# A change to a kernel

A Trainium2 kernel in Tile for eight cores. Each change is traced through the code before it is run; then its result is given, and at the end why.

## The reference

~~~python
import numpy as np
import jax
import jax.numpy as jnp
def _softmax(x, axis=-1):
    return jax.nn.softmax(x, axis=axis)
def _gelu(x):
    return jax.nn.gelu(x, approximate=True)
def _silu(x):
    return jax.nn.silu(x)
def _sigmoid(x):
    return jax.nn.sigmoid(x)
def _layernorm(x, axis=-1, eps=1e-05):
    m = jnp.mean(x, axis=axis, keepdims=True)
    v = jnp.var(x, axis=axis, keepdims=True)
    return (x - m) / jnp.sqrt(v + eps)
def _scatter_add(tgt, idx, src, axis=0):
    return tgt.at[idx].add(src)
def _segment_sum(src, seg, n):
    return jax.ops.segment_sum(src, seg, n)
kernel_name = 'mk_adj_ffn_d1_adj_r2_ceccd5'
def setup_float32(seed: int=0):
    np.random.seed(seed)
    _w = jnp.asarray
    def _rec_inputs():
        import jax
        import jax.numpy as jnp
        _gk = jax.random.key(0)
        x = -0.0002928 + 1 * jax.random.normal(jax.random.fold_in(_gk, 1), (16, 512, 128), jnp.float32)
        _a = jax.random.bernoulli(jax.random.fold_in(_gk, 2), 0.03125, (16, 512, 512))
        _a = jnp.logical_or(_a, jnp.swapaxes(_a, -1, -2))
        _a = jnp.logical_or(_a, jnp.eye(512, dtype=bool))
        _af = _a.astype(jnp.float32)
        _af = _af * jax.random.uniform(jax.random.fold_in(_gk, 3), (16, 512, 512), jnp.float32, 0.05, 1)
        adj = _af
        return (x, adj)
    x, adj = _rec_inputs()
    def _L0_gnn_setup():
        import jax, jax.numpy as jnp
        import numpy as np
        key = jax.random.key(0)
        k1, k2, k3, k4 = jax.random.split(key, 4)
        B, N, F_in, F_out = (8, 1024, 128, 128)
        x = jax.random.normal(k1, (B, N, F_in), dtype=jnp.float32)
        adj = jax.random.uniform(k2, (B, N, N), dtype=jnp.float32)
        stdv = 1.0 / np.sqrt(F_out)
        weight = jax.random.uniform(k3, (F_in, F_out), dtype=jnp.float32, minval=-stdv, maxval=stdv)
        bias = jax.random.uniform(k4, (F_out,), dtype=jnp.float32, minval=-stdv, maxval=stdv)
        return {'x': x, 'adj': adj, 'weight': weight, 'bias': bias}
    _L0_gnn_all = _L0_gnn_setup()
    _L0_gnn_in = {k: v for k, v in _L0_gnn_all.items() if k in ('weight', 'bias')}
    del _L0_gnn_all
    def _L0_ffn_setup():
        import jax, jax.numpy as jnp
        import numpy as np
        TOP_K = 2
        LN_EPS = 1e-05
        key = jax.random.key(0)
        ks = jax.random.split(key, 8)
        B, S, D, E, H = (16, 512, 128, 8, 512)
        x = jax.random.normal(ks[0], (B, S, D), dtype=jnp.float32)
        Wr = jax.random.normal(ks[1], (D, E), dtype=jnp.float32) * 0.1
        br = jnp.zeros((E,), dtype=jnp.float32)
        ln_g = jnp.ones((E, D), dtype=jnp.float32)
        ln_b = jnp.zeros((E, D), dtype=jnp.float32)
        W1 = jax.random.normal(ks[2], (E, D, H), dtype=jnp.float32) * (1.0 / np.sqrt(D))
        b1 = jnp.zeros((E, H), dtype=jnp.float32)
        W2 = jax.random.normal(ks[3], (E, H, D), dtype=jnp.float32) * (1.0 / np.sqrt(H))
        b2 = jnp.zeros((E, D), dtype=jnp.float32)
        return {'x': x, 'Wr': Wr, 'br': br, 'ln_g': ln_g, 'ln_b': ln_b, 'W1': W1, 'b1': b1, 'W2': W2, 'b2': b2}
    _L0_ffn_all = _L0_ffn_setup()
    _L0_ffn_in = {k: v for k, v in _L0_ffn_all.items() if k in ('Wr', 'br', 'ln_g', 'ln_b', 'W1', 'b1', 'W2', 'b2')}
    del _L0_ffn_all
    return {'x': x, 'adj': adj, 'L0_gnn_weight': _L0_gnn_in['weight'], 'L0_gnn_bias': _L0_gnn_in['bias'], 'L0_ffn_Wr': _L0_ffn_in['Wr'], 'L0_ffn_br': _L0_ffn_in['br'], 'L0_ffn_ln_g': _L0_ffn_in['ln_g'], 'L0_ffn_ln_b': _L0_ffn_in['ln_b'], 'L0_ffn_W1': _L0_ffn_in['W1'], 'L0_ffn_b1': _L0_ffn_in['b1'], 'L0_ffn_W2': _L0_ffn_in['W2'], 'L0_ffn_b2': _L0_ffn_in['b2']}
def reference_float32(x, adj, L0_gnn_weight, L0_gnn_bias, L0_ffn_Wr, L0_ffn_br, L0_ffn_ln_g, L0_ffn_ln_b, L0_ffn_W1, L0_ffn_b1, L0_ffn_W2, L0_ffn_b2):
    import jax
    import jax.numpy as jnp
    def _L0_gnn_ref(x, adj, weight, bias):
        import jax, jax.numpy as jnp
        import numpy as np
        support = jnp.einsum('bni,io->bno', x, weight)
        out = jnp.einsum('bnm,bmo->bno', adj, support)
        return out + bias
    def _L0_ffn_ref(x, Wr, br, ln_g, ln_b, W1, b1, W2, b2):
        import jax, jax.numpy as jnp
        import numpy as np
        TOP_K = 2
        LN_EPS = 1e-05
        B, S, D = x.shape
        N = B * S
        xt = x.reshape(N, D)
        logits = xt @ Wr + br
        probs = jax.nn.softmax(logits, axis=-1)
        top_p, top_idx = jax.lax.top_k(probs, TOP_K)
        weights = top_p / top_p.sum(axis=-1, keepdims=True)
        mu = xt.mean(axis=-1, keepdims=True)
        var = ((xt - mu) ** 2).mean(axis=-1, keepdims=True)
        xn = (xt - mu) * jax.lax.rsqrt(var + LN_EPS)
        xe = xn[None, :, :] * ln_g[:, None, :] + ln_b[:, None, :]
        h = jax.nn.gelu(jnp.einsum('end,edh->enh', xe, W1) + b1[:, None, :], approximate=False)
        y = jnp.einsum('enh,ehd->end', h, W2) + b2[:, None, :]
        y_tok = jnp.transpose(y, (1, 0, 2))
        sel = jnp.take_along_axis(y_tok, top_idx[:, :, None], axis=1)
        out = (weights[:, :, None] * sel).sum(axis=1)
        return out.reshape(B, S, D)
    x = x + _L0_gnn_ref(_layernorm(x, axis=-1), adj, L0_gnn_weight, L0_gnn_bias)
    x = x + _L0_ffn_ref(_layernorm(x, axis=-1), L0_ffn_Wr, L0_ffn_br, L0_ffn_ln_g, L0_ffn_ln_b, L0_ffn_W1, L0_ffn_b1, L0_ffn_W2, L0_ffn_b2)
    return x
_drawn_inputs = setup_float32
def setup_float32(seed=0):
    import zlib
    import numpy as np
    out = dict(_drawn_inputs(seed))
    spreads = {'L0_ffn_br': (0.0, 0.1),
     'L0_ffn_ln_g': (1.0, 0.2),
     'L0_ffn_ln_b': (0.0, 0.355),
     'L0_ffn_b1': (0.0, 0.357),
     'L0_ffn_b2': (0.0, 0.1)}
    factors = {}
    for name, (base, spread) in spreads.items():
        noise = np.random.default_rng([zlib.crc32(name.encode()), seed]).standard_normal(out[name].shape)
        drawn = base * np.exp(spread * noise) if base else spread * noise
        out[name] = jnp.asarray(drawn.astype(out[name].dtype))
    for name, factor in factors.items():
        out[name] = (out[name] * factor).astype(out[name].dtype)
    return out
def setup_inputs():
    return {k: jnp.asarray(v).astype(jnp.bfloat16) for k, v in setup_float32(0).items()}
def reference(**inputs):
    out = reference_float32(**{k: v.astype(jnp.float32) for k, v in inputs.items()})
    return jax.tree.map(lambda v: v.astype(jnp.bfloat16), out)
~~~

## The kernel

This version passes the check below.

~~~python
import contextlib
import ml_dtypes
import numpy as np
import concourse.bass as bass
import concourse.tile as tile
from concourse import mybir
from concourse.replica_groups import get_cc_xor_peer_info
BF = mybir.dt.bfloat16
F32 = mybir.dt.float32
ALU = mybir.AluOpType
ACTF = mybir.ActivationFunctionType
ENG = mybir.EngineType
EPS = 1e-5
E, D, H, NT, NB = 8, 128, 512, 4, 2
def input_shard_spec():
    ax = ("core_a", "core_b", "hbm")
    return {"x": (ax, None, None), "adj": (ax, None, None)}
def kernel(tc, ins, outs):
    nc = tc.nc
    ins = {k: v[tuple(slice(None) for _ in v.shape)] for k, v in ins.items()}
    x, adj, out = ins["x"], ins["adj"], outs[0][:, :, :]
    c_np = np.zeros((128, 256), dtype=np.float32)
    c_np[:, :128] = np.eye(128)
    c_np[:, 128:] = np.eye(128)
    c_np[127, 128:] = -1.0
    c_np[:, 255] = 0.0
    c_d = nc.inline_tensor(c_np.astype(ml_dtypes.bfloat16), name="const_c")
    with contextlib.ExitStack() as st:
        cp = st.enter_context(tc.sbuf_pool(name="cp", bufs=1))
        wk = st.enter_context(tc.sbuf_pool(name="wk", bufs=2))
        hp = st.enter_context(tc.sbuf_pool(name="hp", bufs=4))
        psX = st.enter_context(tc.psum_pool(name="psX", bufs=1))
        psZ = st.enter_context(tc.psum_pool(name="psZ", bufs=1))
        psH = st.enter_context(tc.psum_pool(name="psH", bufs=2))
        psY = st.enter_context(tc.psum_pool(name="psY", bufs=2))
        def T(name, shape, dt=BF):
            return cp.tile(shape, dt, name=name)
        xA = [T(f"xA{b}", [128, NT, D]) for b in range(NB)]
        xB1, xb1, biasb = T("xB1", [128, NT, D]), T("xb1", [128, NT, D], F32), T("biasb", [128, D])
        xb0 = T("xb0", [128, NT, D], F32)
        b1s, selb = T("b1s", [E, H]), T("selb", [E, E, 128])
        adjT = [T(f"adjT{b}", [128, NT, 512]) for b in range(NB)]
        xT = [T(f"xT{b}", [128, 1, 512]) for b in range(NB)]
        W, Wr, WT = T("W", [128, D]), T("Wr", [128, E]), T("WT", [128, D])
        cst_c = T("cst_c", [128, 256])
        ident, Mc = cst_c[:, 0:128], cst_c[:, 128:256]
        pack, packT = T("pack", [128, 128]), T("packT", [128, 33])
        brb = T("brb", [128, E])
        W1, W2 = T("W1", [128, E, H]), T("W2", [128, E, NT, D])
        b1z, B32 = T("b1z", [128, E, H]), T("B32", [NT * E, NT, D])
        L, W1f = T("L", [128, E, 128]), T("W1f", [128, E, NT, D])
        wwh, wwl, cst = T("wwh", [128, E]), T("wwl", [128, E]), T("cst", [128, 16], F32)
        ones = T("ones", [128, 512])
        epst = T("epst", [128, 2], F32)
        xn0 = [T(f"xn0_{b}", [128, NT, D]) for b in range(NB)]
        xn = [T(f"xn{b}", [128, NT, D]) for b in range(NB)]
        zT = [T(f"zT{b}", [128, NT, 128]) for b in range(NB)]
        xnT = [T(f"xnT{b}", [128, 512]) for b in range(NB)]
        G = [T(f"G{b}", [128, NT, E], F32) for b in range(NB)]
        Gb = [T(f"Gb{b}", [128, NT, E]) for b in range(NB)]
        GT = [T(f"GT{b}", [NT * E, 128]) for b in range(NB)]
        acc = [T(f"acc{b}", [128, NT, D], F32) for b in range(NB)]
        pieces = [(0, 0, 4), (1, 0, 2), (1, 2, 2)]
        fin = [T(f"fin{i}", [128, n, D]) for i, (b, t0, n) in enumerate(pieces)]
        recv = [T(f"recv{i}", [128, 7, n, D]) for i, (b, t0, n) in enumerate(pieces)]
        mv1 = [T(f"mv1_{b}", [128, NT, 2], F32) for b in range(NB)]
        mv2 = [T(f"mv2_{b}", [128, NT, 2], F32) for b in range(NB)]
        r1 = [T(f"r1_{b}", [128, NT], F32) for b in range(NB)]
        ru = [T(f"ru_{b}", [128, NT, 2], F32) for b in range(NB)]
        V, P, A, PE = nc.vector, nc.gpsimd, nc.scalar, nc.tensor
        man = tc.manual_schedule(engines={ENG.PE, ENG.Activation, ENG.DVE, ENG.Pool, ENG.SP})
        man.__enter__()
        w1v = ins["L0_ffn_W1"].rearrange("e d h -> d e h")
        w2v = ins["L0_ffn_W2"].rearrange("e (c p) d -> p e c d", c=NT)
        mhalf = T("mhalf", [128, NT, 2], F32)
        warm = T("warm", [128, 2], F32)
        x0v = x[0].rearrange("(t p) d -> p t d", p=128)
        P.memset(pack[:], 0.0)
        V.memset(epst[:, 0:1], EPS)
        V.memset(epst[:, 1:2], EPS * EPS)
        V.memset(ones[:].bitcast(F32), float(np.array([0x3F803F80], np.uint32).view(np.float32)[0]))
        nc.sync.dma_start(out=xA[0][:, 0:2], in_=x0v[:, 0:2])
        nc.scalar.dma_start(out=xA[0][:, 2:4], in_=x0v[:, 2:4])
        nc.sync.dma_start_transpose(out=adjT[0][:, :, 0:256], in_=adj[0][0:256])
        nc.scalar.dma_start(out=cst_c[:], in_=c_d[:])
        A.activation(warm[:], epst[:], ACTF.Abs_reciprocal_sqrt)
        P.dma_start(out=pack[0:8], in_=ins["L0_ffn_ln_g"][:, :])
        P.dma_start(out=pack[8:16], in_=ins["L0_ffn_ln_b"][:, :])
        P.dma_start(out=pack[32:33], in_=ins["L0_gnn_bias"][None, :])
        P.dma_start(out=b1s[:], in_=ins["L0_ffn_b1"][:, :])
        P.dma_start(out=biasb[:], in_=ins["L0_gnn_bias"][None, :].broadcast_to([128, D]))
        nc.sync.dma_start_transpose(out=adjT[0][:, :, 256:512], in_=adj[0][256:512])
        nc.scalar.dma_start(out=W1[:, 0:1], in_=w1v[:, 0:1])
        nc.scalar.dma_start(out=W[:], in_=ins["L0_gnn_weight"][:, :])
        P.dma_start(out=Wr[:], in_=ins["L0_ffn_Wr"][:, :])
        nc.sync.dma_start_transpose(out=xT[0][:], in_=x[0])
        nc.sync.dma_start(out=W1[:, 1:2], in_=w1v[:, 1:2])
        nc.sync.dma_start(out=W1[:, 2:4], in_=w1v[:, 2:4])
        nc.sync.dma_start(out=W2[:, 0:2], in_=w2v[:, 0:2])
        nc.sync.dma_start(out=xA[1][:], in_=x[1].rearrange("(t p) d -> p t d", p=128))
        nc.sync.dma_start_transpose(out=adjT[1][:], in_=adj[1])
        nc.sync.dma_start(out=W1[:, 4:6], in_=w1v[:, 4:6])
        nc.sync.dma_start_transpose(out=xT[1][:], in_=x[1])
        nc.sync.dma_start(out=W2[:, 2:4], in_=w2v[:, 2:4])
        nc.sync.dma_start(out=xB1[:], in_=x[1].rearrange("(p t) d -> p t d", t=NT))
        nc.sync.dma_start(out=W1[:, 6:8], in_=w1v[:, 6:8])
        nc.sync.dma_start(out=W2[:, 4:8], in_=w2v[:, 4:8])
        P.dma_start(out=brb[:], in_=ins["L0_ffn_br"][None, :].broadcast_to([128, E]))
        V.memset(mhalf[:], -0.5)
        V.memset(selb[:].bitcast(F32), 0.0)
        for b in range(NB):
            V.memset(xn[b][:, :, 127:128], 1.0)
        def junk(n, cols=512):
            jp = psY.tile([128, 512], F32, name="jp", tag="py")
            for _ in range(n):
                PE.matmul(jp[:, 0:cols], lhsT=ones[:, 0:128], rhs=ones[:, 0:cols], start=True, stop=True)
        def bn(mv, src, ts):
            s6 = wk.tile([128, NT, 6], F32, name="s6")
            for t in ts:
                V.bn_stats(s6[:, t], src(t))
            for t in ts:
                V.bn_aggr(mv[:, t], s6[:, t])
        def ln1_apply(b, eng, ts=range(NT)):
            for t in ts:
                eng.tensor_scalar(xn0[b][:, t], xA[b][:, t], mv1[b][:, t, 0:1], r1[b][:, t : t + 1],
                                  op0=ALU.subtract, op1=ALU.mult)
        def adj_cols(b, m, t0, nt):
            if b == 0:
                return adjT[0][:, m, t0 * 128 : (t0 + nt) * 128]
            return adjT[b][:, m, :].rearrange("p (q t) -> p t q", t=NT)[:, t0 : t0 + nt]
        def x_cols(b):
            if b == 0:
                return xT[0][:, 0, :].rearrange("p (t q) -> p t q", t=NT)
            return xT[b][:, 0, :].rearrange("p (q t) -> p t q", t=NT)
        def lg_mm(b, lg):
            xTv = x_cols(b)
            for t in range(NT):
                PE.matmul(lg[:, t], lhsT=zT[b][:, t], rhs=wwh[:], start=True, stop=False)
                PE.matmul(lg[:, t], lhsT=zT[b][:, t], rhs=wwl[:], start=False, stop=False)
                PE.matmul(lg[:, t], lhsT=xTv[:, t], rhs=Wr[:], start=False, stop=True)
        def ln2_apply(b, src, ts):
            for t in ts:
                V.tensor_scalar(xn[b][:, t, 0:127], src(t)[:, 0:127], mv2[b][:, t, 0:1], ru[b][:, t, 1:2],
                                op0=ALU.subtract, op1=ALU.mult)
        def xn_tr(b, tp, ts):
            for k, t in enumerate(ts):
                PE.transpose(tp[:, k * 128 : (k + 1) * 128], xn[b][:, t, :], ident)
        def routing(b, lg):
            sh = [128, NT, E]
            rl, t1, rl2, rl3, rl4 = (wk.tile(sh, F32, name=f"rl{k}") for k in range(5))
            V.tensor_tensor(rl[:], lg[:], cst[:, 8:16].unsqueeze(1).broadcast_to(sh), op=ALU.add)
            V.tensor_tensor(t1[:], cst[:, 0:8].unsqueeze(1).broadcast_to(sh), mv2[b][:, :, 0:1].broadcast_to(sh), op=ALU.mult)
            yield
            V.tensor_tensor(rl2[:], rl[:], t1[:], op=ALU.subtract)
            yield
            V.tensor_tensor(rl3[:], rl2[:], ru[b][:, :, 0:1].broadcast_to(sh), op=ALU.mult)
            yield
            V.tensor_tensor(rl4[:], rl3[:], brb[:].unsqueeze(1).broadcast_to(sh), op=ALU.add)
            yield
            m8 = wk.tile([128, NT, 8], F32, name="m8")
            for t in range(NT):
                V.max(m8[:, t], rl4[:, t])
            yield
            d12, th = wk.tile([128, NT, 1], F32, name="d12"), wk.tile([128, NT, 1], F32, name="th")
            V.tensor_tensor(d12[:], m8[:, :, 0:1], m8[:, :, 1:2], op=ALU.subtract)
            e1, e2, ep, em, eh, g0 = (wk.tile(sh, F32, name=f"e{k}") for k in range(6))
            for k, ek in ((0, e1), (1, e2)):
                V.tensor_tensor(ek[:], rl4[:], m8[:, :, k : k + 1].broadcast_to(sh), op=ALU.is_equal)
            yield
            A.activation(th[:], d12[:], ACTF.Tanh, scale=0.5)
            V.tensor_tensor(ep[:], e1[:], e2[:], op=ALU.add)
            V.tensor_tensor(em[:], e1[:], e2[:], op=ALU.subtract)
            yield
            V.tensor_scalar(eh[:], ep[:], 1.0, 0.5, op0=ALU.min, op1=ALU.mult)
            V.scalar_tensor_tensor(g0[:], em[:], 0.5, th[:].broadcast_to(sh), op0=ALU.mult, op1=ALU.mult)
            yield
            V.tensor_tensor(G[b][:], g0[:], eh[:], op=ALU.add)
            V.tensor_tensor(Gb[b][:], g0[:], eh[:], op=ALU.add)
        def gate_T(b):
            gtp = psX.tile([NT * E, 128], BF, name="gtp", tag="px")
            PE.transpose(gtp[:], Gb[b][:].rearrange("p t e -> p (t e)"), ident)
            V.tensor_copy(GT[b][:], gtp[:])
        def b2_acc(b):
            b2p = psX.tile([128, NT, D], F32, name="b2p", tag="px")
            PE.matmul(b2p[:], lhsT=GT[b][:], rhs=B32[:], start=True, stop=True)
            V.tensor_tensor(acc[b][:], b2p[:], acc[b][:], op=ALU.add)
        def fold_mm(e, pool=None, tag="py"):
            ps = (pool or psY).tile([128, H], F32, name="fps", tag=tag)
            PE.matmul(ps[:], lhsT=L[:, e, :], rhs=W1[:, e, :], start=True, stop=(e >= 4))
            if e < 4:
                PE.matmul(ps[:], lhsT=selb[:, e, :], rhs=b1s[:], start=False, stop=True)
            return ps
        def fold_ev(e, eng, ps):
            wf = W1f[:, e].rearrange("p c q -> p (c q)")
            if e >= 4:
                V.tensor_tensor(wf, ps[:], b1z[:, e], op=ALU.add)
            else:
                (A.copy if eng is A else V.tensor_copy)(wf, ps[:])
        def mk_L(e, k):
            P.tensor_tensor(L[:, e : e + k], Mc.unsqueeze(1).broadcast_to([128, k, 128]),
                            packT[:, e : e + k].unsqueeze(2).broadcast_to([128, k, 128]), op=ALU.mult)
            P.tensor_copy(L[:, e : e + k, 127], packT[:, 8 + e : 8 + e + k])
        hs = {}
        def Hs(b, e, g):
            hps = psH.tile([128, NT, 256], F32, name="hps", tag="ph")
            for c in range(NT):
                PE.matmul(hps[:, c], lhsT=W1f[:, e, c], rhs=xnT[b][:, g * 256 : (g + 1) * 256], start=True, stop=True)
            h = hp.tile([128, NT, 256], BF, name="h")
            A.activation(h[:], hps[:], ACTF.Gelu)
            hs[b, e, g] = h
        def Ys(b, e, g, pool=None, tag="py"):
            h = hs.pop((b, e, g))
            yp = (pool or psY).tile([128, 2, D], F32, name="yp", tag=tag)
            for t in range(2):
                for c in range(NT):
                    PE.matmul(yp[:, t], lhsT=h[:, c, t * 128 : (t + 1) * 128], rhs=W2[:, e, c],
                              start=(c == 0), stop=(c == NT - 1))
            return yp
        def comb(b, e, g, yp):
            for t in range(2):
                tt = 2 * g + t
                if e == E - 1:
                    dst = fin[0][:, tt] if b == 0 else fin[1 + g][:, t]
                else:
                    dst = acc[b][:, tt]
                base = acc[b][:, tt]
                V.scalar_tensor_tensor(dst, yp[:, t], G[b][:, tt, e : e + 1], base, op0=ALU.mult, op1=ALU.add)
        steps = [(0, e, g) for g in range(2) for e in range(4)]
        steps += [(0, e, g) for e in range(4, E) for g in range(2)]
        steps += [(1, e, g) for g in range(2) for e in range(E)]
        for g in range(2):
            bn(mv1[0], lambda t: xA[0][:, t], (2 * g, 2 * g + 1))
            A.activation(r1[0][:, 2 * g : 2 * g + 2], mv1[0][:, 2 * g : 2 * g + 2, 1], ACTF.Abs_reciprocal_sqrt, bias=epst[:, 0:1])
        ln1_apply(0, V)
        junk(8)
        V.tensor_copy(selb[:, :, 127], ident[0:E, 0:E])
        pkT = psX.tile([128, 128], BF, name="pkT", tag="px")
        wtp = psZ.tile([128, 128], BF, name="wtp", tag="pz")
        PE.transpose(pkT[:], pack[:], ident)
        A.copy(packT[:], pkT[:, 0:33])
        mk_L(0, 1)
        def xb_add(b, xv, t0, nt):
            xb = (xb0, xb1)[b]
            P.tensor_tensor(xb[:, t0 : t0 + nt], xv[:, t0 : t0 + nt], biasb[:].unsqueeze(1).broadcast_to([128, nt, D]), op=ALU.add)
        xb_add(0, xA[0], 0, 2)
        mk_L(1, 1)
        xb_add(0, xA[0], 2, 2)
        mk_L(2, 2)
        zps = [psH.tile([128, NT, 256], F32, name=f"zp{g}", tag="ph") for g in range(2)]
        gps = [psX.tile([128, NT, D], F32, name="gp", tag="px"), psZ.tile([128, NT, D], F32, name="gp1", tag="pz")]
        def z_mm(g):
            for m in range(NT):
                PE.matmul(zps[g][:, 0], lhsT=xn0[0][:, m], rhs=adj_cols(0, m, 2 * g, 2), start=(m == 0), stop=(m == NT - 1))
            A.copy(zT[0][:, 2 * g : 2 * g + 2], zps[g][:, 0].rearrange("p (t q) -> p t q", q=128))
        def gnn0(g):
            for t in range(2):
                PE.matmul(gps[g][:, t], lhsT=zT[0][:, 2 * g + t], rhs=W[:], start=True, stop=True)
            V.tensor_tensor(acc[0][:, 2 * g : 2 * g + 2], gps[g][:, 0:2], xb0[:, 2 * g : 2 * g + 2], op=ALU.add)
        gsrc = lambda t: acc[0][:, t]
        def u_of(ts, k, c):
            A.activation(ru[0][:, ts[0] : ts[1] + 1, k], mv2[0][:, ts[0] : ts[1] + 1, 1], ACTF.Abs_reciprocal_sqrt,
                         bias=epst[:, k : k + 1], scale=c)
        z_mm(0)
        f0 = fold_mm(0)
        fold_ev(0, A, f0)
        gnn0(0)
        z_mm(1)
        PE.transpose(wtp[:], W[:], ident)
        A.copy(WT[:], wtp[:])
        wwp = psY.tile([128, 32], F32, name="wwp", tag="py")
        bn(mv2[0], gsrc, (0, 1))
        u_of((0, 1), 1, 1.0 + EPS)
        u_of((0, 1), 0, 1.0)
        A.activation(warm[:], epst[:], ACTF.Gelu)
        gnn0(1)
        f1 = fold_mm(1)
        PE.matmul(wwp[:, 0:8], lhsT=WT[:], rhs=Wr[:], start=True, stop=True)
        PE.matmul(wwp[:, 8:16], lhsT=ones[:, 0:128], rhs=Wr[:], start=True, stop=True)
        PE.matmul(wwp[:, 16:24], lhsT=packT[:, 32:33].broadcast_to([128, 128]), rhs=Wr[:], start=True, stop=True)
        ln2_apply(0, gsrc, (0, 1))
        s6h = wk.tile([128, 2, 6], F32, name="s6h")
        for t in range(2):
            V.bn_stats(s6h[:, t], acc[0][:, 2 + t])
        tp0 = psH.tile([128, 256], BF, name="tp0", tag="ph")
        f2 = fold_mm(2, psX, "px")
        xn_tr(0, tp0, (0, 1))
        V.tensor_copy(xnT[0][:, 0:256], tp0[:])
        for t in range(2):
            V.bn_aggr(mv2[0][:, 2 + t], s6h[:, t])
        V.tensor_copy(wwh[:], wwp[:, 0:8])
        V.tensor_copy(cst[:], wwp[:, 8:24])
        vv0 = wk.tile([128, 2, 2], F32, name="vv0")
        P.tensor_scalar(vv0[:, :, 1], mv2[0][:, 2:4, 1], 1.0 + EPS, EPS * EPS, op0=ALU.mult, op1=ALU.add)
        P.tensor_scalar(vv0[:, :, 0], mv2[0][:, 2:4, 1], EPS, None, op0=ALU.add)
        P.tensor_tensor(ru[0][:, 2:4], vv0[:], mhalf[:, 0:2], op=ALU.pow)
        Hs(*steps[0])
        lg0 = psY.tile([128, NT, E], F32, name="lg", tag="py")
        fold_ev(1, V, f1)
        V.tensor_tensor(wwl[:], wwp[:, 0:8], wwh[:], op=ALU.subtract)
        lg_mm(0, lg0)
        rt = routing(0, lg0)
        Hs(*steps[1])
        f3 = fold_mm(3, psZ, "pz")
        fold_ev(2, V, f2)
        next(rt)
        next(rt)
        Hs(*steps[2])
        fold_ev(3, V, f3)
        mk_L(4, 2)
        mk_L(6, 2)
        P.memset(b1z[:, 4:8].bitcast(F32), 0.0)
        nc.sync.dma_start(out=b1z[127:128, 4:8], in_=ins["L0_ffn_b1"][None, 4:8, :])
        P.memset(B32[:].bitcast(F32), 0.0)
        for t in range(NT):
            nc.sync.dma_start(out=B32[8 * t : 8 * t + 8, t], in_=ins["L0_ffn_b2"][:, :])
        yps = [Ys(*steps[0])]
        ln2_apply(0, gsrc, (2, 3))
        tp1 = psX.tile([128, 256], BF, name="tp1", tag="px")
        xn_tr(0, tp1, (2, 3))
        next(rt)
        s6b = wk.tile([128, NT, 6], F32, name="s6b")
        V.bn_stats(s6b[:, 0], xA[1][:, 0])
        next(rt)
        V.tensor_copy(xnT[0][:, 256:512], tp1[:])
        Hs(*steps[3])
        yps.append(Ys(*steps[1]))
        for k in range(3):
            next(rt)
            V.bn_stats(s6b[:, 1 + k], xA[1][:, 1 + k])
        next(rt, None)
        V.bn_aggr(mv1[1][:, 0], s6b[:, 0])
        V.bn_aggr(mv1[1][:, 1], s6b[:, 1])
        next(rt, None)
        V.bn_aggr(mv1[1][:, 2], s6b[:, 2])
        V.bn_aggr(mv1[1][:, 3], s6b[:, 3])
        for _ in rt:
            pass
        for i in range(2):
            comb(*steps[i], yps[i])
        s1 = {}
        def weave(i):
            fm = {4: (4, psX, "px"), 5: (5, psZ, "pz"), 6: (6, psX, "px"), 10: (7, psZ, "pz")}.get(i)
            if fm:
                s1["f", fm[0]] = fold_mm(*fm)
            if i == 2:
                ve = wk.tile([128, NT], F32, name="ve")
                P.tensor_scalar(ve[:], mv1[1][:, :, 1], EPS, None, op0=ALU.add)
                P.tensor_tensor(r1[1][:], ve[:], mhalf[:, :, 0], op=ALU.pow)
                ln1_apply(1, P)
            if i == 4:
                fold_ev(4, V, s1["f", 4])
            if i == 5:
                fold_ev(5, V, s1["f", 5])
            if i == 6:
                fold_ev(6, V, s1["f", 6])
                xb_add(1, xB1, 0, NT)
            if i in (6, 7):
                if i == 6:
                    s1["zp"] = psZ.tile([128, NT, 128], F32, name="zp1", tag="pz")
                for m in ((0, 1) if i == 6 else (2, 3)):
                    PE.matmul(s1["zp"][:], lhsT=xn0[1][:, m], rhs=adj_cols(1, m, 0, NT), start=(m == 0), stop=(m == NT - 1))
                if i == 7:
                    A.copy(zT[1][:], s1["zp"][:])
            if i == 8:
                gp = psX.tile([128, NT, D], F32, name="gp", tag="px")
                for t in range(NT):
                    PE.matmul(gp[:, t], lhsT=zT[1][:, t], rhs=W[:], start=True, stop=True)
                s1["lg"] = psZ.tile([128, NT, E], F32, name="lg1", tag="pz")
                lg_mm(1, s1["lg"])
                V.tensor_tensor(acc[1][:], gp[:], xb1[:], op=ALU.add)
                bn(mv2[1], lambda t: acc[1][:, t], range(NT))
                vv = wk.tile([128, NT, 2], F32, name="vv")
                P.tensor_scalar(vv[:, :, 1], mv2[1][:, :, 1], 1.0 + EPS, EPS * EPS, op0=ALU.mult, op1=ALU.add)
                P.tensor_tensor(ru[1][:, :, 1], vv[:, :, 1], mhalf[:, :, 1], op=ALU.pow)
                P.tensor_scalar(vv[:, :, 0], mv2[1][:, :, 1], EPS, None, op0=ALU.add)
                P.tensor_tensor(ru[1][:, :, 0], vv[:, :, 0], mhalf[:, :, 0], op=ALU.pow)
            if i == 9:
                s1["rt"] = routing(1, s1["lg"][:])
                next(s1["rt"])
            if i in (10, 11, 14, 15):
                t = {10: 0, 11: 1, 14: 2, 15: 3}[i]
                ln2_apply(1, lambda t: acc[1][:, t], (t,))
            if i == 10:
                fold_ev(7, V, s1["f", 7])
            if i in (12, 16):
                g = i // 16
                tp = psZ.tile([128, 256], BF, name=f"tp1{g}", tag="pz")
                xn_tr(1, tp, (2 * g, 2 * g + 1))
                V.tensor_copy(xnT[1][:, g * 256 : (g + 1) * 256], tp[:])
            if i == 10:
                for k in range(3):
                    P.memset(recv[k][:].bitcast(F32), 0.0)
            if 10 <= i <= 14:
                next(s1["rt"], None)
            if i == 15:
                for _ in s1["rt"]:
                    pass
            if i == 10:
                gate_T(0)
            if i == 11:
                b2_acc(0)
            if i == 18:
                gate_T(1)
            if i == 19:
                b2_acc(1)
        n = len(steps)
        for i in range(2, n):
            if i + 2 < n:
                Hs(*steps[i + 2])
            yp = Ys(*steps[i], *{2: (psX, "px"), 3: (psZ, "pz")}.get(i, ()))
            comb(*steps[i], yp)
            weave(i)
        man.__exit__(None, None, None)
        ov = [out.rearrange("(r b) (t p) d -> b p r t d", b=NB, t=NT)[0], out.rearrange("(r b) (p t) d -> b p r t d", b=NB, t=NT)[1]]
        with tc.collective(replica_groups=[list(range(8))], shared_outs=[r[:] for r in recv], sems=3) as cc:
            for i, (b, t0, nt) in enumerate(pieces):
                for arm in tc.SwitchCoreId([ENG.Pool], n=512):
                    rank = arm.logical % 8
                    if rank != 0:
                        peer = get_cc_xor_peer_info(arm.logical, rank, node_id_4=arm.node_id_4)
                        cc.remote_dma(recv[i][:, rank - 1], fin[i][:], remote_sem=cc.sems[i], pid=peer.peer_pid,
                                      routing_id=peer.peer_routing_id, dma_engine_mask=peer.peer_dma_mask)
                    else:
                        tot = 0
                        cc.wait_entry_barrier(synchronizes=[recv[i][:]])
                        for r in range(1, 8):
                            pr = get_cc_xor_peer_info(arm.logical, r, node_id_4=arm.node_id_4)
                            tot += bin(pr.peer_dma_mask).count("1")
                        cc.wait_inc(cc.sems[i], tot, acquire=[recv[i][:]])
                nc.sync.dma_start(out=ov[b][:, 0, t0 : t0 + nt, :], in_=fin[i][:])
                if b == 0:
                    for r in range(1, 8):
                        nc.sync.dma_start(out=ov[b][:, r], in_=recv[i][:, r - 1])
                else:
                    nc.sync.dma_start(out=ov[b][:, 1:8, t0 : t0 + nt, :].rearrange("p r t d -> p r (t d)"),
                                      in_=recv[i][:].rearrange("p r t d -> p r (t d)"))
~~~

## The check

Each version is built for the chip and then run in the instruction-level simulator with its race detector on. The run must end, and the outputs must be finite and agree with the reference within bounds. A version can fail by a data race, a semaphore race, a deadlock, NaN or inf, wrong values, a read of memory that it has not written, or a refusal by the build. The simulator fills memory that was never written with NaN and refuses most reads of bytes that still belong to an earlier tile. Tile gives a tile its slot at its first write; tiles of one tag take their slots in the order in which the code first writes them, while other ready work may be reordered; a deadlock over slots is found when the kernel is built.

## Change 1, to the kernel above

~~~diff
--- before.py
+++ after.py
@@ -38,13 +38,13 @@
         xA = [T(f"xA{b}", [128, NT, D]) for b in range(NB)]
         xB1, xb1, biasb = T("xB1", [128, NT, D]), T("xb1", [128, NT, D], F32), T("biasb", [128, D])
         xb0 = T("xb0", [128, NT, D], F32)
-        b1s, selb = T("b1s", [E, H]), T("selb", [E, E, 128])
+        b1s, selb = T("b1s", [E, H]), T("selb", [E, 2, 128])
         adjT = [T(f"adjT{b}", [128, NT, 512]) for b in range(NB)]
         xT = [T(f"xT{b}", [128, 1, 512]) for b in range(NB)]
-        W, Wr, WT = T("W", [128, D]), T("Wr", [128, E]), T("WT", [128, D])
+        W, Wr, WT = T("W", [128, D]), T("Wr", [128, E]), T("WT", [128, 2 * D])
         cst_c = T("cst_c", [128, 256])
         ident, Mc = cst_c[:, 0:128], cst_c[:, 128:256]
-        pack, packT = T("pack", [128, 128]), T("packT", [128, 33])
+        pack, packT = T("pack", [128, 128]), T("packT", [128, 16])
         brb = T("brb", [128, E])
         W1, W2 = T("W1", [128, E, H]), T("W2", [128, E, NT, D])
         b1z, B32 = T("b1z", [128, E, H]), T("B32", [NT * E, NT, D])
@@ -86,16 +86,17 @@
         A.activation(warm[:], epst[:], ACTF.Abs_reciprocal_sqrt)
         P.dma_start(out=pack[0:8], in_=ins["L0_ffn_ln_g"][:, :])
         P.dma_start(out=pack[8:16], in_=ins["L0_ffn_ln_b"][:, :])
-        P.dma_start(out=pack[32:33], in_=ins["L0_gnn_bias"][None, :])
+        P.dma_start(out=biasb[:], in_=ins["L0_gnn_bias"][None, :].broadcast_to([128, D]))
         P.dma_start(out=b1s[:], in_=ins["L0_ffn_b1"][:, :])
-        P.dma_start(out=biasb[:], in_=ins["L0_gnn_bias"][None, :].broadcast_to([128, D]))
+        nc.sync.dma_start(out=W[:], in_=ins["L0_gnn_weight"][:, :])
         nc.sync.dma_start_transpose(out=adjT[0][:, :, 256:512], in_=adj[0][256:512])
         nc.scalar.dma_start(out=W1[:, 0:1], in_=w1v[:, 0:1])
-        nc.scalar.dma_start(out=W[:], in_=ins["L0_gnn_weight"][:, :])
         P.dma_start(out=Wr[:], in_=ins["L0_ffn_Wr"][:, :])
+        P.memset(b1z[:, 4:8].bitcast(F32), 0.0)
         nc.sync.dma_start_transpose(out=xT[0][:], in_=x[0])
         nc.sync.dma_start(out=W1[:, 1:2], in_=w1v[:, 1:2])
         nc.sync.dma_start(out=W1[:, 2:4], in_=w1v[:, 2:4])
+        nc.sync.dma_start(out=b1z[127:128, 2:8], in_=ins["L0_ffn_b1"][None, 2:8, :])
         nc.sync.dma_start(out=W2[:, 0:2], in_=w2v[:, 0:2])
         nc.sync.dma_start(out=xA[1][:], in_=x[1].rearrange("(t p) d -> p t d", p=128))
         nc.sync.dma_start_transpose(out=adjT[1][:], in_=adj[1])
@@ -108,6 +109,7 @@
         P.dma_start(out=brb[:], in_=ins["L0_ffn_br"][None, :].broadcast_to([128, E]))
         V.memset(mhalf[:], -0.5)
         V.memset(selb[:].bitcast(F32), 0.0)
+        V.memset(b1z[:, 2:4].bitcast(F32), 0.0)
         for b in range(NB):
             V.memset(xn[b][:, :, 127:128], 1.0)
         def junk(n, cols=512):
@@ -177,7 +179,7 @@
             V.tensor_tensor(G[b][:], g0[:], eh[:], op=ALU.add)
             V.tensor_tensor(Gb[b][:], g0[:], eh[:], op=ALU.add)
         def gate_T(b):
-            gtp = psX.tile([NT * E, 128], BF, name="gtp", tag="px")
+            gtp = psZ.tile([NT * E, 128], BF, name="gtp", tag="pz")
             PE.transpose(gtp[:], Gb[b][:].rearrange("p t e -> p (t e)"), ident)
             V.tensor_copy(GT[b][:], gtp[:])
         def b2_acc(b):
@@ -186,13 +188,13 @@
             V.tensor_tensor(acc[b][:], b2p[:], acc[b][:], op=ALU.add)
         def fold_mm(e, pool=None, tag="py"):
             ps = (pool or psY).tile([128, H], F32, name="fps", tag=tag)
-            PE.matmul(ps[:], lhsT=L[:, e, :], rhs=W1[:, e, :], start=True, stop=(e >= 4))
-            if e < 4:
+            PE.matmul(ps[:], lhsT=L[:, e, :], rhs=W1[:, e, :], start=True, stop=(e >= 2))
+            if e < 2:
                 PE.matmul(ps[:], lhsT=selb[:, e, :], rhs=b1s[:], start=False, stop=True)
             return ps
         def fold_ev(e, eng, ps):
             wf = W1f[:, e].rearrange("p c q -> p (c q)")
-            if e >= 4:
+            if e >= 2:
                 V.tensor_tensor(wf, ps[:], b1z[:, e], op=ALU.add)
             else:
                 (A.copy if eng is A else V.tensor_copy)(wf, ps[:])
@@ -206,7 +208,11 @@
             for c in range(NT):
                 PE.matmul(hps[:, c], lhsT=W1f[:, e, c], rhs=xnT[b][:, g * 256 : (g + 1) * 256], start=True, stop=True)
             h = hp.tile([128, NT, 256], BF, name="h")
-            A.activation(h[:], hps[:], ACTF.Gelu)
+            if (b, e, g) == steps[-1]:
+                for t in range(2):
+                    A.activation(h[:, :, t * 128 : (t + 1) * 128], hps[:, :, t * 128 : (t + 1) * 128], ACTF.Gelu)
+            else:
+                A.activation(h[:], hps[:], ACTF.Gelu)
             hs[b, e, g] = h
         def Ys(b, e, g, pool=None, tag="py"):
             h = hs.pop((b, e, g))
@@ -233,11 +239,11 @@
             A.activation(r1[0][:, 2 * g : 2 * g + 2], mv1[0][:, 2 * g : 2 * g + 2, 1], ACTF.Abs_reciprocal_sqrt, bias=epst[:, 0:1])
         ln1_apply(0, V)
         junk(8)
-        V.tensor_copy(selb[:, :, 127], ident[0:E, 0:E])
+        V.tensor_copy(selb[:, :, 127], ident[0:E, 0:2])
         pkT = psX.tile([128, 128], BF, name="pkT", tag="px")
-        wtp = psZ.tile([128, 128], BF, name="wtp", tag="pz")
+        wtp = psZ.tile([128, 256], BF, name="wtp", tag="pz")
         PE.transpose(pkT[:], pack[:], ident)
-        A.copy(packT[:], pkT[:, 0:33])
+        A.copy(packT[:], pkT[:, 0:16])
         mk_L(0, 1)
         def xb_add(b, xv, t0, nt):
             xb = (xb0, xb1)[b]
@@ -265,7 +271,8 @@
         fold_ev(0, A, f0)
         gnn0(0)
         z_mm(1)
-        PE.transpose(wtp[:], W[:], ident)
+        PE.transpose(wtp[:, 0:128], W[:], ident)
+        PE.transpose(wtp[:, 128:256], biasb[:], ident)
         A.copy(WT[:], wtp[:])
         wwp = psY.tile([128, 32], F32, name="wwp", tag="py")
         bn(mv2[0], gsrc, (0, 1))
@@ -274,17 +281,17 @@
         A.activation(warm[:], epst[:], ACTF.Gelu)
         gnn0(1)
         f1 = fold_mm(1)
-        PE.matmul(wwp[:, 0:8], lhsT=WT[:], rhs=Wr[:], start=True, stop=True)
+        PE.matmul(wwp[:, 0:8], lhsT=WT[:, 0:128], rhs=Wr[:], start=True, stop=True)
         PE.matmul(wwp[:, 8:16], lhsT=ones[:, 0:128], rhs=Wr[:], start=True, stop=True)
-        PE.matmul(wwp[:, 16:24], lhsT=packT[:, 32:33].broadcast_to([128, 128]), rhs=Wr[:], start=True, stop=True)
+        PE.matmul(wwp[:, 16:24], lhsT=WT[:, 128:256], rhs=Wr[:], start=True, stop=True)
         ln2_apply(0, gsrc, (0, 1))
         s6h = wk.tile([128, 2, 6], F32, name="s6h")
         for t in range(2):
             V.bn_stats(s6h[:, t], acc[0][:, 2 + t])
         tp0 = psH.tile([128, 256], BF, name="tp0", tag="ph")
-        f2 = fold_mm(2, psX, "px")
         xn_tr(0, tp0, (0, 1))
         V.tensor_copy(xnT[0][:, 0:256], tp0[:])
+        f2 = fold_mm(2, psX, "px")
         for t in range(2):
             V.bn_aggr(mv2[0][:, 2 + t], s6h[:, t])
         V.tensor_copy(wwh[:], wwp[:, 0:8])
@@ -293,14 +300,14 @@
         P.tensor_scalar(vv0[:, :, 1], mv2[0][:, 2:4, 1], 1.0 + EPS, EPS * EPS, op0=ALU.mult, op1=ALU.add)
         P.tensor_scalar(vv0[:, :, 0], mv2[0][:, 2:4, 1], EPS, None, op0=ALU.add)
         P.tensor_tensor(ru[0][:, 2:4], vv0[:], mhalf[:, 0:2], op=ALU.pow)
+        fold_ev(1, A, f1)
         Hs(*steps[0])
         lg0 = psY.tile([128, NT, E], F32, name="lg", tag="py")
-        fold_ev(1, V, f1)
         V.tensor_tensor(wwl[:], wwp[:, 0:8], wwh[:], op=ALU.subtract)
         lg_mm(0, lg0)
         rt = routing(0, lg0)
+        f3 = fold_mm(3, psZ, "pz")
         Hs(*steps[1])
-        f3 = fold_mm(3, psZ, "pz")
         fold_ev(2, V, f2)
         next(rt)
         next(rt)
@@ -308,8 +315,6 @@
         fold_ev(3, V, f3)
         mk_L(4, 2)
         mk_L(6, 2)
-        P.memset(b1z[:, 4:8].bitcast(F32), 0.0)
-        nc.sync.dma_start(out=b1z[127:128, 4:8], in_=ins["L0_ffn_b1"][None, 4:8, :])
         P.memset(B32[:].bitcast(F32), 0.0)
         for t in range(NT):
             nc.sync.dma_start(out=B32[8 * t : 8 * t + 8, t], in_=ins["L0_ffn_b2"][:, :])
@@ -339,7 +344,7 @@
             comb(*steps[i], yps[i])
         s1 = {}
         def weave(i):
-            fm = {4: (4, psX, "px"), 5: (5, psZ, "pz"), 6: (6, psX, "px"), 10: (7, psZ, "pz")}.get(i)
+            fm = {4: (4, psX, "px"), 5: (5, psZ, "pz"), 6: (6, psX, "px"), 9: (7, psX, "px")}.get(i)
             if fm:
                 s1["f", fm[0]] = fold_mm(*fm)
             if i == 2:
@@ -380,7 +385,7 @@
             if i in (10, 11, 14, 15):
                 t = {10: 0, 11: 1, 14: 2, 15: 3}[i]
                 ln2_apply(1, lambda t: acc[1][:, t], (t,))
-            if i == 10:
+            if i == 9:
                 fold_ev(7, V, s1["f", 7])
             if i in (12, 16):
                 g = i // 16
@@ -397,7 +402,7 @@
                     pass
             if i == 10:
                 gate_T(0)
-            if i == 11:
+            if i == 12:
                 b2_acc(0)
             if i == 18:
                 gate_T(1)
~~~

### Trace

1. The hunks in order.
   - `selb` shrinks to `[E, 2, 128]`, `WT` grows to `[128, 256]`, `packT` shrinks to `[128, 16]`.
   - The DMA of the bias into `pack[32:33]` goes. The `biasb` load moves up, and the `W` load moves to the sync queue. `P.memset(b1z[:, 4:8])` moves up, and a sync DMA now fills `b1z[127:128, 2:8]` before the `W2[:, 0:2]` load.
   - After the `selb` memset comes a new `V.memset(b1z[:, 2:4])`.
   - `gtp` moves from psX/`px` to psZ/`pz`.
   - The thresholds in `fold_mm` and `fold_ev` go from 4 to 2.
   - The last Gelu is split in two.
   - The `selb` diagonal, `wtp` width and `packT` copy are resized. A second transpose (of `biasb`) goes to `wtp[:, 128:256]`, and the `wwp` products read the two halves of `WT`.
   - `f2` moves below `xn_tr`. `fold_ev(1)` moves to ScalarE before `Hs(*steps[0])`. `f3` moves before `Hs(*steps[1])`. The late `b1z` fill is removed.
   - In `weave`, fold 7 moves to i=9 on `px`, and `b2_acc(0)` moves to i=12.

2. `selb`. Does the smaller tile cover every use? `fold_mm` reads `selb[:, e, :]` only for e=0 and 1. `V.tensor_copy(selb[:, :, 127], ident[0:E, 0:2])` is [8,2] on both sides and writes 1 at (k=e, e). The product then puts `b1s[e]` in row 127. The shapes fit and the zero fill comes first on the same engine.

3. `packT` and the bias term. `mk_L` reads columns e and 8+e, at most 15, so 16 columns suffice. Column 32 was read only by the third `wwp` product. Its replacement is `WT[:, 128:256]`, the transpose of `biasb`. All 128 rows of `biasb` hold the bias, so element [d, p] is bias[d], the same stationary operand as the broadcast column. `wtp` is 256 bf16 = 512 bytes, inside a bank, and both transposes precede `A.copy(WT[:], wtp[:])`. The two transposes write disjoint columns and never accumulate, so the second clearing the bits does no harm. Closed.

4. `b1z`, who writes each byte and when. Code order is:
   `P.memset(b1z[:, 4:8].bitcast(F32), 0.0)`, then
   `nc.sync.dma_start(out=b1z[127:128, 2:8], in_=ins["L0_ffn_b1"][None, 2:8, :])`, then, several DMAs further down and after `V.memset(selb...)`,
   `V.memset(b1z[:, 2:4].bitcast(F32), 0.0)`.
   For experts 4 to 7 the zero fill precedes the DMA, so row 127 ends with b1.
   For experts 2 and 3 the order is reversed: does the memset spare row 127? Its slice is `[:, 2:4]`, all 128 partitions, so partition 127 is included. The accesses overlap on partition 127, experts 2 and 3, 2 × 512 bf16. Tile records the write after write in program order, so the memset waits for the DMA and then writes zeros over b1[2] and b1[3]. No later line writes `b1z`, since the old late fill is removed.

5. Do experts 2 and 3 depend on those bytes? With the threshold now 2, `fold_mm(2)` and `fold_mm(3)` issue one matmul with `stop=True` and skip the `selb`/`b1s` term. `fold_ev` runs `V.tensor_tensor(wf, ps[:], b1z[:, e], op=ALU.add)` with a `b1z` slice of all zeros. Row 127 of `W1f[:, 2]` and `W1f[:, 3]` thus holds only the ln_b part, because `L[:, e, 127]` is `packT[:, 8+e]`. Since `xn` column 127 is 1.0, row 127 is the hidden bias. b1 is missing for two of eight experts.

6. How big is that? The setup draws b1 with spread 0.357. Through Gelu, whose slope averages about one half, the hidden change is about 0.2 per unit. W2 has standard deviation 1/sqrt(512) over 512 hidden units, so y moves by about 0.2 per element. With a gate near one half that is about 0.1, for the roughly 44% of tokens that pick expert 2 or 3. The output has a spread near 2, so the difference is several percent on those rows. It is finite and far above bf16 rounding of a typical value. The bound itself is not printed.

7. Could the stalled memset deadlock? VectorE waits for the `b1z` DMA. The sync entries in front of it are loads of `xA`, `adjT`, `W`, `xT` and `W1`, none fed by VectorE. The DMA also waits for the Pool memset, in front of which stand only the `pack` memset and Pool DMAs; the `pack` ones wait on Pool's own memset. The wait ends, late but certainly.

8. Slots of `py` (two). In write order: `jp`, f0, f1, `wwp`, `lg0`. `lg0` takes f1's slot. `fold_ev(1, A, f1)` stands on ScalarE before the Gelu of step 0, and f1's matmuls are earlier on TensorE, so the slot is freed. `W1f[:, 1]` is written before `Hs(*steps[1])` reads it.

9. Slots of `px` and `pz` (one each). f2 follows `gp`, read by the VectorE add in `gnn0(0)`. `tp1` follows f2, freed by `fold_ev(2, V, f2)`, which is written before it. f3 follows `gp1`, likewise read earlier. In the weave, the `px` order at i=8, 9 and 12 is gp, f7, b2p, each drained on VectorE in its own turn. The `pz` order is `zp1`, `lg1`, `gtp`, then the tile of i=12. `lg1` is read by the first routing step at i=9, before `gate_T(0)` at i=10. `gate_T(1)` at i=18 follows the i=16 tile. No cycle.

10. Order of the rest. `b2_acc(0)` at i=12 adds into `acc[0]` before `comb` of i=14 and 15, where e=7 writes `fin[0]`. `W1f[:, 7]`, ready at i=9, is first read by `Hs(*steps[14])` at i=12. The split Gelu writes both halves of all four chunks of `h`, so `Ys` reads nothing unwritten.

11. Forecast. The scheduling moves close. The finding of steps 4 and 5 holds on every schedule: a zero fill ordered after the DMA erases b1 of experts 2 and 3. The values stay finite, so the comparison with the reference should be where it fails, the only doubt being the width of the bound.

Verdict before the run: it gives wrong values (chance of passing: 5 in 100).

### Result

The version gave wrong values.

~~~text
AssertionError: relative error 4.230515e-02 > 2e-2
assert 0.04230514535197944 < 0.02
~~~

## Trying a fix

Steps 4 and 5 found this fault: the missing b1 of experts 2 and 3 accounts for the relative error 4.230515e-02 against the limit 2e-2. The repair orders the zero fill of `b1z[:, 2:4]` before the DMA into `b1z[127:128, 2:8]`.

~~~diff
--- before.py
+++ after.py
@@ -94,4 +94,5 @@
         P.dma_start(out=Wr[:], in_=ins["L0_ffn_Wr"][:, :])
         P.memset(b1z[:, 4:8].bitcast(F32), 0.0)
+        V.memset(b1z[:, 2:4].bitcast(F32), 0.0)
         nc.sync.dma_start_transpose(out=xT[0][:], in_=x[0])
         nc.sync.dma_start(out=W1[:, 1:2], in_=w1v[:, 1:2])
@@ -110,5 +111,4 @@
         V.memset(mhalf[:], -0.5)
         V.memset(selb[:].bitcast(F32), 0.0)
-        V.memset(b1z[:, 2:4].bitcast(F32), 0.0)
         for b in range(NB):
             V.memset(xn[b][:, :, 127:128], 1.0)
~~~

Both zero fills now precede the one DMA that fills row 127, so b1 survives for experts 2 to 7. The DMA gains a wait on VectorE, whose earlier instructions are only memsets of `epst` and `ones`, so no cycle arises. No tile or byte count changes. The failing version built and ran to the value comparison; the remaining risk is a smaller value error hidden under the first. Chance of passing: 95 in 100.

The patched version passed the check.

The pass confirms that ordering the zero fill before the DMA is enough; the patched version was not run on a chip. The patch cures the fault by moving one line, and gives up neither part of the change nor an overlap that the result could use. The DMA's new wait on VectorE is the order that the data needs. The fill of `b1z[:, 4:8]` already stood above the DMA, so it needs no mending.

## Why change 1 failed

Tile orders overlapping writes as the code writes them, so a zero fill that stands below a DMA on the same bytes wipes what the DMA brought. This comes from program order, whichever engines write.

The previous kernel was safe: `P.memset(b1z[:, 4:8]...)` stood above its DMA of `4:8`, and experts 2 and 3 took b1 through `selb`. A chip would compute the same wrong values (not run), since the order is enforced.

The trace in hindsight. The forecast was right, by the real cause. Step 4 decided it, and step 5 showed that the erased bytes were needed. One figure is loosely derived: step 6, "roughly 44% of tokens that pick expert 2 or 3". Even picks of two distinct experts out of eight give 1 − 15/28, about 46%. The 44% equals 1 − 0.75², as if one expert could be picked twice; the real share depends on the routing and is not printed. The conclusion stands.

Step 6 left the bound open, and the message settled it. The run ended in a comparison, which agrees with step 7's claim of no deadlock. The patched version passed with the slot and fold moves of steps 8 to 10 in place, so the check found no second fault behind the first.

To carry over. When a zero fill and a DMA that patches one row of the same tile are moved or widened, check for every slice that the fill stands above the DMA in the code; Tile keeps that order faithfully, even when it erases the data.
